# A change to a kernel

A Trainium2 kernel in raw Bass. Each change is traced through the code before it is run; then its result is given, and at the end why.

## The inputs

The reference program's inputs, by name, type and shape:

~~~text
x: float32 [32, 64, 256]
ctx_2048: float32 [32, 64, 256]
mask_1xSxS2_ff0: float32 [1, 64, 64]
L0_attn_Wq: float32 [256, 256]
L0_attn_Wk: float32 [256, 128]
L0_attn_Wv: float32 [256, 128]
L0_attn_Wo: float32 [256, 256]
L0_attn_lam_q1: float32 [8]
L0_attn_lam_k1: float32 [8]
L0_attn_lam_q2: float32 [8]
L0_attn_lam_k2: float32 [8]
L0_attn_g: float32 [16]
L0_xattn_W: float32 [64, 64]
L0_ffn_select_weight: float32 [8, 256, 8]
L0_ffn_select_mean_diff: float32 [8, 256]
L0_ffn_imp_center: float32 [8]
L0_ffn_imp_slope: float32 [8]
L0_ffn_lora_update: float32 [8, 256, 8]
L0_ffn_lora_degen: float32 [8, 256, 8]
L0_ffn_bias_w: float32 [8, 256]
L0_ffn_debias_w: float32 [8, 256]
L1_attn_A_log: float32 [32]
L1_attn_D: float32 [32]
L1_attn_B_w: float32 [64, 256]
L1_attn_B_b: float32 [64]
L1_attn_C_w: float32 [64, 256]
L1_attn_C_b: float32 [64]
L1_attn_dt_w: float32 [32, 256]
L1_attn_dt_b: float32 [32]
L1_attn_out_w: float32 [256, 256]
L1_attn_out_b: float32 [256]
L1_xattn_Wq: float32 [256, 2048]
L1_xattn_bq: float32 [2048]
L1_xattn_Wk: float32 [256, 512]
L1_xattn_bk: float32 [512]
L1_xattn_Wv: float32 [256, 512]
L1_xattn_bv: float32 [512]
L1_xattn_Wo: float32 [2048, 256]
L1_xattn_qn_w: float32 [128]
L1_xattn_kn_w: float32 [128]
L1_ffn_Wg: float32 [8, 256, 256]
L1_ffn_Wu: float32 [8, 256, 256]
L1_ffn_Wd: float32 [8, 256, 256]
L1_ffn_Ga: float32 [2, 256, 64]
L1_ffn_Gb: float32 [2, 64, 256]
L1_ffn_Ua: float32 [2, 256, 64]
L1_ffn_Ub: float32 [2, 64, 256]
L1_ffn_Da: float32 [2, 256, 64]
L1_ffn_Db: float32 [2, 64, 256]
L1_ffn_Wr: float32 [256, 8]
L1_ffn_temperature: float32 [1]
~~~

## The kernel

This version passes the check below. Parts that the changes do not touch are left out, as marked.

~~~python
import math
from contextlib import ExitStack
import numpy as np
import concourse.bass as bass
from concourse import mybir
F32 = mybir.dt.float32
F32R = mybir.dt.float32r
BF16 = mybir.dt.bfloat16
ALU = mybir.AluOpType
ACT = mybir.ActivationFunctionType
AX = mybir.AxisListType
P = 128
BATCH, SEQ, E = 32, 64, 256
TILES = BATCH * SEQ // P
# ... lines 15 to 22 left out
        self.nc, self.ctx, self.dram = nc, ctx, dram
        self.psum = ctx.enter_context(nc.psum_tensor("psum", [P, 8, 512], F32))
# ... lines 25 to 28 left out
    def sb(self, name, shape, dtype=F32):
        return self.ctx.enter_context(self.nc.sbuf_tensor(name, shape, dtype))
    def sem(self, name):
        self.semaphores.append(self.nc.alloc_semaphore(name=name))
        return self.semaphores[-1]
# ... lines 34 to 44 left out
        sb = lambda name, shape: scope.enter_context(nc.sbuf_tensor(f"{stage}_{name}", shape, F32))
        self.core = core
        self.sum2, self.half = sb("sum2", [P, TILES]), sb("half", [P, TILES])
# ... lines 48 to 76 left out
class FirstRows:
    PARTS = 4
    def __init__(self, core):
        self.core = core
# ... lines 81 to 87 left out
        core = self.core
# ... lines 89 to 92 left out
        core = self.core
# ... lines 94 to 98 left out
D_HEADS, D_KV_HEADS, D_HD = 16, 8, 8
# ... lines 100 to 102 left out
def differential_attention(core):
    nc, dram, ps, ident = core.nc, core.dram, core.psum, core.ident
    with ExitStack() as scope:
        sb = lambda name, shape, dt=F32: scope.enter_context(nc.sbuf_tensor(f"da_{name}", shape, dt))
        sem = lambda name: core.sem(f"da_{name}")
# ... lines 108 to 123 left out
        values = sb("values", [P, 2, D_KV_HEADS, 64])
# ... lines 125 to 133 left out
        loaded = sem("loaded")
        consts_set, lam_ready, lam_dots, lam_exps, wo_scaled, lam_steps = (
            sem(n) for n in ("consts_set", "lam_ready", "lam_dots", "lam_exps", "wo_scaled", "lam_steps"))
# ... lines 137 to 146 left out
        def pipeline(eng, turn):
            first, last = 1, TILES - 3
# ... lines 149 to 154 left out
        def started(t, first):
            return not isinstance(t, int) or t >= first
# ... lines 157 to 243 left out
        def _(dve):
# ... lines 245 to 251 left out
            heads = ps[:, 6:8, :].rearrange("p r (g c) -> p r g c", c=64)
            sums = [heads[:, r, :, 0:34].rearrange("p g (h d) -> p g h d", d=17)[:, :, :, D_DV] for r in range(2)]
            weighted = [heads[:, r, :, 0:34].rearrange("p g (h d) -> p g h d", d=17)[:, :, :, 0:D_DV] for r in range(2)]
            pair = lambda a: a.rearrange("p (g h) -> p g h", h=2)
# ... lines 256 to 437 left out
C_HEADS, C_HD = 8, 8
PARTS = 3
STACK = PARTS * C_HD
# ... lines 441 to 443 left out
RING = 4
V_COLS = 32
SELU_SCALE, SELU_ALPHA = 1.0507009873554805, 1.6732632423543772
def feature_attention(core):
    nc, dram, ps, ident = core.nc, core.dram, core.psum, core.ident
    with ExitStack() as scope:
        sb = lambda name, shape, dt=F32: scope.enter_context(nc.sbuf_tensor(f"fa_{name}", shape, dt))
        sem = lambda name: core.sem(f"fa_{name}")
# ... lines 452 to 461 left out
        values = sb("values", [P, RING, 2, 2 * C_HEADS, V_COLS])
# ... lines 463 to 473 left out
        loaded, ones_loaded, consts_set, cleared_values, scaled_rstd = (sem(n) for n in ("loaded", "ones_loaded", "consts_set", "cleared_values", "scaled_rstd"))
# ... lines 475 to 487 left out
        def pipeline(eng, turn):
            first, last = 1, TILES - 3
# ... lines 490 to 498 left out
        def started(t, first):
            return not isinstance(t, int) or t >= first
        @block.sync
        def _(sp):
# ... lines 503 to 508 left out
            def load(t, slot, round):
# ... lines 510 to 513 left out
                of = dram["q_parts"][:, groups, :].rearrange("r g f -> r (g f)")
                sp.dma_start(q_stack[0:PARTS * STACK, slot].rearrange("p b h f -> p (b h f)"),
                             of[:, None].to_broadcast([STACK, PARTS, 2 * C_HEADS * E])).then_inc(stacked[slot], 16)
                first = dram["k_parts"][0:STACK, groups, :].rearrange("r g f -> r (g f)")
                row = first.ap[0][0]
                of = bass.AP(first.tensor, first.offset, [[row, STACK], [C_HD * row, PARTS], [1, 2 * C_HEADS * E]])
# ... lines 520 to 702 left out
        def _(pe):
# ... lines 704 to 725 left out
            def mix(tile, slot, b, half):
                pe.wait_ge(exp_done, 8 * tile + (4 * b + 2 * half + 2))
                if half == 0:
                    if b or started(tile, 1):
                        pe.wait_ge(mixed_ready, 2 * tile + b)
                    pe.wait_ge(values_ready, tile + 1)
                for k in range(2):
                    for c in range(4):
                        h = 4 * half + c
                        done = nc.tensor.matmul(ps[32 * c:32 * c + 32, 6, half * E:(half + 1) * E], values[:, slot, k, 8 * b + h, :],
                                                probs[:, h // 2, h % 2, k, :], start=(k == 0), stop=(k == 1), skip_group_check=True)
                done.then_inc(mixed_done, 1)
# ... lines 738 to 750 left out
            def turn(t, ring, rounds, valid):
                def heads(b, g):
# ... lines 753 to 806 left out
F_N, F_S, F_H = 8, 8, 8
# ... lines 808 to 812 left out
def selected_update(core):
    nc, dram, ps, ident = core.nc, core.dram, core.psum, core.ident
    with ExitStack() as scope:
        sb = lambda name, shape, dt=F32: scope.enter_context(nc.sbuf_tensor(f"ff_{name}", shape, dt))
        sem = lambda name: core.sem(f"ff_{name}")
# ... lines 818 to 821 left out
        center, slope, first = sb("center", [P, F_N]), sb("slope", [P, F_N]), sb("first", [P, F_N])
# ... lines 823 to 827 left out
        raw, dist, gate, hot = (sb(name, [P, TILES, F_N]) for name in ("raw", "dist", "gate", "hot"))
# ... lines 829 to 832 left out
        loaded, zeroed, shift_step, shift_psum, shift_ready = (sem(n) for n in ("loaded", "zeroed", "shift_step", "shift_psum", "shift_ready"))
# ... lines 834 to 839 left out
        def pipeline(eng, turn, before):
            first, last = 2, TILES - before
# ... lines 842 to 850 left out
        def started(t, first):
            return not isinstance(t, int) or t >= first
# ... lines 853 to 1014 left out
LEVELS = SEQ.bit_length() - 1
S_GROUP = 4
S_GROUPS = TILES // S_GROUP
def state_space(core, staged):
    nc, dram, ps, ident = core.nc, core.dram, core.psum, core.ident
    with ExitStack() as scope:
        sb = lambda name, shape, dt=F32: scope.enter_context(nc.sbuf_tensor(f"ss_{name}", shape, dt))
        sem = lambda name: core.sem(f"ss_{name}")
# ... lines 1023 to 1041 left out
        weights_loaded, loaded, next_weights = (sem(n) for n in ("weights_loaded", "loaded", "next_weights"))
# ... lines 1043 to 1052 left out
        XT_BANK, SCORES_BANK, DT_BANK, SPANS_BANK = 0, 3, 4, 6
# ... lines 1054 to 1057 left out
        def pipeline(eng, turn, before):
            first = 3
# ... lines 1060 to 1068 left out
        def started(t, first):
            return not isinstance(t, int) or t >= first
# ... lines 1071 to 1107 left out
        def _(act):
            act.preload_act_table_set(EXP_LN)
            ln.on_scalar(act)
            def keep_xT(g):
# ... lines 1112 to 1114 left out
                for c in range(KC):
                    nc.scalar.copy(xT[:, g % 2, c], ps[:, XT_BANK + c, :]).then_inc(xT_ready, 1)
            def biased_bc(g):
# ... lines 1118 to 1120 left out
                nc.scalar.activation(bc[:, g % 2], ps[:, bc_bank(g), :], ACT.Identity, bias=bias_bc[:]).then_inc(bc_ready, 1)
            def softplus_tail(g):
# ... lines 1123 to 1125 left out
                nc.scalar.activation(dt_tail[:, of_group(g)], dt_tail[:, of_group(g)], ACT.Ln, bias=1.0).then_inc(tail_log, 1)
            def keep_scores(g):
                act.wait_ge(scored, g + 1)
                nc.scalar.copy(scoresT[:, of_group(g)].rearrange("p t q -> p (t q)"), ps[:, SCORES_BANK, :]).then_inc(scores_ready, 1)
# ... lines 1130 to 1142 left out
            act.wait_ge(loaded, LOADS)
# ... lines 1144 to 1159 left out
            def turn(t, place, valid):
                if valid(t):
                    act.wait_ge(y_psum, t + 1)
                    nc.scalar.copy(yT[:, place(0)], ps[:, 6, 0:E]).then_inc(yT_ready, 1)
            pipeline(act, turn, 2)
        @block.vector
        def _(dve):
# ... lines 1167 to 1189 left out
            def own_terms(g):
                dve.wait_ge(scores_ready, g + 1)
                nc.vector.tensor_tensor(same[:], scoresT[:, of_group(g)], ident[:, None, :].to_broadcast([P, S_GROUP, P]), ALU.mult).then_inc(own_step, 1)
# ... lines 1193 to 1200 left out
            def decayed_steps(g):
                dve.wait_ge(decay_ready, 2 * g + 2)
                nc.vector.tensor_tensor(decay_dt[:, of_group(g)], decay[:, of_group(g)],
                                        dt[:, of_group(g), None, :].to_broadcast([P, S_GROUP, LEVELS, S_HEADS]), ALU.mult).then_inc(decay_dt_ready, 1)
# ... lines 1205 to 1216 left out
            dve.wait_ge(loaded, LOADS)
# ... lines 1218 to 1235 left out
            def turn(t, place, valid):
                if valid(t):
# ... lines 1238 to 1240 left out
                    nc.vector.tensor_tensor(outputs[:].rearrange("p m (h d) -> p m h d", d=S_HD),
                                            ps[:, 3 * place(0):3 * place(0) + 3, :].rearrange("p k (m h d) -> p (k m) h d", m=2, d=S_HD),
                                            decay[:, t, :, :, None].to_broadcast([P, LEVELS, S_HEADS, S_HD]), ALU.mult).then_inc(outputs_ready, 1)
# ... lines 1244 to 1257 left out
        def _(pe):
# ... lines 1259 to 1288 left out
            def span(g):
# ... lines 1290 to 1292 left out
                for m in range(LEVELS):
                    k, at = SPANS_BANK + m // (LEVELS // 2), m % (LEVELS // 2)
# ... lines 1295 to 1302 left out
            pe.wait_ge(loaded, LOADS)
# ... lines 1304 to 1314 left out
            def turn(t, place, valid):
# ... lines 1316 to 1337 left out
                if valid(t):
                    pe.wait_ge(own_ready, t + 1)
                    pe.wait_ge(sums_ready, t + 1)
                    if isinstance(t, int) and t == 0:
                        pe.wait_ge(decay_ready, 2 * S_GROUPS)
                    for c in range(KC):
                        columns = slice(c * P, (c + 1) * P)
                        y = ps[:, 6, columns]
                        nc.tensor.matmul(y, own_rows[:, place(0), columns], ident[:], start=True, stop=False)
                        for m in range(LEVELS // 2):
                            done = nc.tensor.matmul(y, sums[:, place(0), m, columns], ident[:], start=False, stop=(m == LEVELS // 2 - 1))
                    done.then_inc(y_psum, 1)
            pipeline(pe, turn, 2)
G_HEADS, G_KV, G_HD = 16, 4, 128
G_GROUP = G_HEADS // G_KV
Q_COLS, KV_COLS = G_HEADS * G_HD, G_KV * G_HD
G_CHUNK = Q_COLS // G_KV
def three_passes(nc, out, lhsT, rhs, start, stop):
    for k, (i, j) in enumerate(((0, 0), (1, 0), (0, 1))):
        done = nc.tensor.matmul(out, lhsT[i], rhs[j], start=start and k == 0, stop=stop and k == 2)
    return done
def grouped_attention(core, raw):
    nc, dram, ps, ident = core.nc, core.dram, core.psum, core.ident
    with ExitStack() as scope:
        sb = lambda name, shape, dt=F32: scope.enter_context(nc.sbuf_tensor(f"ga_{name}", shape, dt))
        sem = lambda name: core.sem(f"ga_{name}")
        ln = RowNorm(core, "ga", scope)
        w_q_high, w_q_low = sb("w_q_high", [P, KC, Q_COLS], F32R), sb("w_q_low", [P, KC, Q_COLS], F32R)
# ... lines 1366 to 1372 stand in the diff
        xn, ctxT_k, ctxT_v = sb("xn", [P, E]), sb("ctxT_k", [P, KC, P]), sb("ctxT_v", [P, KC, P])
        ctxT_high, ctxT_low = sb("ctxT_high", [P, KC, P], F32R), sb("ctxT_low", [P, KC, P], F32R)
        xT_high, xT_low = sb("xT_high", [P, E], F32R), sb("xT_low", [P, E], F32R)
        q, q_scaled = sb("q", [P, Q_COLS]), sb("q_scaled", [P, Q_COLS])
        q_sum, q_log, q_inv = sb("q_sum", [P, G_HEADS]), sb("q_log", [P, G_HEADS]), sb("q_inv", [P, G_HEADS])
# ... lines 1378 to 1392 stand in the diff
        q_psum, q_ready, squares_ready, q_sums, q_logs, q_invs, q_scaled_ready, qT_psum, qT_ready = (
# ... lines 1394 to 1407 stand in the diff
            for t in range(-2, first):
                turn(t, lambda k: 0 <= k < TILES)
            with eng.Fori(first, last) as t:
                turn(t, lambda k: True)
            for t in range(last, TILES + 1):
                turn(t, lambda k: 0 <= k < TILES)
        def started(t, first):
            return not isinstance(t, int) or t >= first
        @block.sync
        def _(sp):
# ... lines 1418 to 1424 stand in the diff
            def turn(t, valid):
                if valid(t + 1):
# ... lines 1427 to 1429 left out
                if valid(t):
                    if started(t, 1):
                        sp.wait_ge(v_psum, t)
                    sp.dma_start(ctxT_v[:], ctx_rows[:, :, bass.ts(t, P)]).then_inc(ctx_v_ready, 16)
                if isinstance(t, int) and t == -1:
                    sp.wait_ge(w_q_split, KC + 1)
                    sp.dma_start(raw[:].rearrange("p (h e) -> p h e", e=E), chunked(dram["ga_w_o"])).then_inc(w_o_loaded, 16)
            pipeline(sp, turn)
            sp.wait_ge(ctx_v_ready, 16 * TILES)
# ... lines 1439 to 1448 stand in the diff
                    columns = slice(HALF * G_HD * half, HALF * G_HD * (half + 1))
                    pool.wait_ge(q_invs, 2 * t + (half + 3))
                    nc.gpsimd.tensor_tensor(q_scaled[:, columns].rearrange("p (h d) -> p h d", d=G_HD), q[:, columns].rearrange("p (h d) -> p h d", d=G_HD),
                                            q_inv[:, heads, None].to_broadcast([P, HALF, G_HD]), ALU.mult).then_inc(q_scaled_ready, 1)
                if valid(t):
                    pool.wait_ge(ctx_highs, t + 1)
                    nc.gpsimd.tensor_tensor(ctxT_low[:], ctxT_v[:], ctxT_high[:].bitcast(F32), ALU.subtract).then_inc(ctx_lows, 1)
                if valid(t + 1):
                    scale_queries(0)
                    pool.wait_ge(k_highs, t + 2)
                    nc.gpsimd.tensor_tensor(k_low[:], k_squares[:], k_high[:].bitcast(F32), ALU.subtract).then_inc(k_lows, 1)
                    scale_queries(1)
                if isinstance(t, int) and t == -2:
                    pool.wait_ge(w_q_highs, 2)
                    nc.gpsimd.tensor_tensor(w_q_low[:, 1, Q_COLS // 2:], raw[:, KC * Q_COLS - Q_COLS // 2:],
                                            w_q_high[:, 1, Q_COLS // 2:].bitcast(F32), ALU.subtract).then_inc(w_q_split, 1)
                if isinstance(t, int) and t == -1:
# ... lines 1466 to 1472 stand in the diff
            act.preload_act_table_set(EXP_LN)
            ln.on_scalar(act)
            act.wait_ge(w_q_highs, 1)
            nc.scalar.copy(w_q_high[:, 1], raw[:, Q_COLS:]).then_inc(w_q_highs, 1)
# ... lines 1477 to 1479 left out
            def query_rms(n, half):
                heads = slice(HALF * half, HALF * (half + 1))
                act.wait_ge(q_sums, 2 * n + (half + 1))
                nc.scalar.activation(q_log[:, heads], q_sum[:, heads], ACT.Ln, bias=rms_eps[:], scale=1.0 / G_HD).then_inc(q_logs, 1)
# ... lines 1484 to 1497 stand in the diff
                    act.wait_ge(ctx_v_ready, 16 * t + 16)
                    nc.scalar.copy(ctxT_high[:], ctxT_v[:]).then_inc(ctx_highs, 1)
# ... lines 1500 to 1516 left out
                if valid(t + 1):
                    act.wait_ge(k_psum, t + 2)
                    for j in range(G_KV):
                        done = nc.scalar.activation(k_raw[:, j * P:(j + 1) * P], ps[:, 2, j * P:(j + 1) * P], ACT.Identity, bias=bias_k[:, j:j + 1])
# ... lines 1521 to 1524 left out
                    nc.scalar.copy(k_high[:], k_squares[:]).then_inc(k_highs, 1)
                    query_rms(t + 1, 1)
                    act.wait_ge(k_sums, t + 2)
                    nc.scalar.activation(k_log[:], ps[:, 2, :], ACT.Ln, bias=rms_eps[:], scale=1.0 / G_HD).then_inc(k_logs, 1)
                    act.wait_ge(k_logs, t + 2)
                    nc.scalar.activation(k_inv[:], k_log[:], ACT.Exp, scale=-0.5).then_inc(k_invs, 1)
                if valid(t):
                    act.wait_ge(probsT_psum, t + 1)
                    nc.scalar.copy(probsT_high[:].rearrange("p (b c) -> p b c", b=2), ps[:, 4:6, :]).then_inc(probsT_highs, 1)
                def take_queries(g):
                    act.wait_ge(qT_psum, 4 * t + (g + 5))
                    nc.scalar.copy(qT[:, 4 * g:4 * g + 4].rearrange("p h t -> p (h t)"), ps[:, g % 2, :]).then_inc(qT_ready, 1)
# ... lines 1537 to 1539 left out
                if valid(t + 2):
                    act.wait_ge(xT_psum, t + 3)
                    nc.scalar.copy(xT_high[:], ps[:, 2, 0:E]).then_inc(xT_highs, 1)
                if valid(t + 1):
                    take_queries(2)
                    take_queries(3)
# ... lines 1546 to 1556 stand in the diff
            ln.on_vector(dve)
            nc.vector.memset(ones[:].bitcast(F32), 1.0)
            nc.vector.memset(rms_eps[:], RMS_EPS).then_inc(consts_set, 1)
# ... lines 1560 to 1566 stand in the diff
            def biased(n, g):
                dve.wait_ge(q_psum, 4 * n + (g + 1))
                nc.vector.tensor_tensor(q[:, g * G_CHUNK:(g + 1) * G_CHUNK], ps[:, g % 2, :], bias_q[:, g * G_CHUNK:(g + 1) * G_CHUNK],
                                        ALU.add).then_inc(q_ready, 1)
            def query_sums(n, half):
                columns = slice(HALF * G_HD * half, HALF * G_HD * (half + 1))
                dve.wait_ge(squares_ready, 4 * n + (2 * half + 2))
                nc.vector.tensor_reduce(q_sum[:, HALF * half:HALF * (half + 1)], q_scaled[:, columns].rearrange("p (h d) -> p h d", d=G_HD),
# ... lines 1575 to 1583 stand in the diff
                                        ALU.subtract).then_inc(w_q_split, 1)
            def gains():
                dve.wait_ge(loaded, LOADS)
                nc.vector.scalar_tensor_tensor(gain[:], gain_q[:], float(np.float32(1.0) / np.sqrt(np.float32(G_HD))), gain_k[:],
                                               ALU.mult, ALU.mult).then_inc(consts_set, 1)
                dve.wait_ge(consts_set, 2)
            def turn(t, valid):
                if isinstance(t, int) and t == -1:
# ... lines 1592 to 1601 stand in the diff
                if valid(t + 2):
                    ln.normalise(xn[:], t + 2).then_inc(xn_ready, 1)
                if valid(t):
                    if isinstance(t, int) and t == 0:
                        dve.wait_ge(w_v_split, 1)
                    dve.wait_ge(turned, t + 1)
                    nc.vector.tensor_tensor(probs[:], ps[:, 6:8, :].rearrange("p k (h s) -> p (k h) s", s=SEQ),
# ... lines 1609 to 1619 stand in the diff
                    query_sums(t + 1, 0)
                if isinstance(t, int) and t == -1:
                    dve.wait_ge(w_o_loaded, 16)
                    nc.vector.tensor_copy(w_o_high[:], raw[:].rearrange("p (h e) -> p h e", e=E)).then_inc(w_o_highs, 1)
# ... lines 1624 to 1628 left out
                if valid(t - 1):
                    mixed_low(t - 1, 2)
                    mixed_low(t - 1, 3)
# ... lines 1632 to 1645 left out
                if valid(t):
                    dve.wait_ge(probsT_highs, t + 1)
                    nc.vector.tensor_tensor(probsT_low[:].rearrange("p (b c) -> p b c", b=2), ps[:, 4:6, :],
                                            probsT_high[:].rearrange("p (b c) -> p b c", b=2).bitcast(F32), ALU.subtract).then_inc(probsT_lows, 1)
                if valid(t + 2):
                    dve.wait_ge(xT_highs, t + 3)
# ... lines 1652 to 1662 stand in the diff
        def _(pe):
            def query(n, g):
                if g >= 2:
                    pe.wait_ge(q_ready, 4 * n + (g - 1))
                for c in range(KC):
                    rows, columns = slice(c * P, (c + 1) * P), slice(g * G_CHUNK, (g + 1) * G_CHUNK)
# ... lines 1669 to 1681 stand in the diff
                    pe.wait_ge(kT_ready, t + 1)
                    if started(t, 1):
                        pe.wait_ge(probsT_lows, t)
                    for j in range(G_KV):
                        pe.wait_ge(qT_ready, 4 * t + (j + 1))
                        for b in range(2):
                            half = slice(SEQ * b, SEQ * b + SEQ)
                            done = nc.tensor.matmul(ps[half, 4 + j // 2, (j % 2) * E:(j % 2 + 1) * E], kT[:, j * P + SEQ * b:j * P + SEQ * b + SEQ],
                                                    qT[:, 4 * j:4 * j + 4, SEQ * b:SEQ * b + SEQ], start=True, stop=True)
                    done.then_inc(scored, 1)
                if valid(t + 1):
                    if isinstance(t, int) and t == -1:
# ... lines 1694 to 1697 left out
                if valid(t):
                    pe.wait_ge(scoresT_ready, t + 1)
                    if started(t, 1):
                        pe.wait_ge(x_ready, t)
# ... lines 1702 to 1717 stand in the diff
                        pe.wait_ge(loaded, LOADS)
                        pe.wait_ge(consts_set, 2)
                    pe.wait_ge(ctx_k_ready, 16 * t + 32)
                    for j in range(G_KV):
                        for c in range(KC):
                            done = nc.tensor.matmul(ps[:, 2, j * P:(j + 1) * P], w_k[:, c, j * P:(j + 1) * P], ctxT_k[:, c],
# ... lines 1724 to 1734 stand in the diff
                            for weight in (w_o_high, w_o_low):
                                nc.tensor.matmul(ps[:, 6, 0:E], mixedT_high[:, h], weight[:, h], start=(h == 0 and weight is w_o_high), stop=False)
                    for j in range(G_KV):
                        pe.wait_ge(mixed_lows, 4 * t + (j - 3))
                        for h in range(4 * j, 4 * j + 4):
                            done = nc.tensor.matmul(ps[:, 6, 0:E], mixedT_low[:, h], w_o_high[:, h], start=False, stop=(h == G_HEADS - 1))
                    done.then_inc(out_psum, 1)
                if valid(t):
                    pe.wait_ge(probs_ready, t + 1)
                    if started(t, 1):
                        pe.wait_ge(mixed_lows, 4 * t)
                    for j in range(G_HEADS // 2):
# ... lines 1747 to 1753 left out
                def turn_queries(g):
# ... lines 1755 to 1759 left out
                    for h in range(4 * g, 4 * g + 4):
                        done = nc.tensor.transpose(ps[:, g % 2, (h % 4) * P:(h % 4 + 1) * P], q_scaled[:, h * G_HD:(h + 1) * G_HD], ident[:])
# ... lines 1762 to 1771 left out
                    done.then_inc(xT_psum, 1)
                if valid(t):
                    if isinstance(t, int) and t == 0:
# ... lines 1775 to 1781 stand in the diff
                    done.then_inc(v_psum, 1)
                if valid(t + 1):
                    turn_queries(2)
                    turn_queries(3)
            pipeline(pe, turn)
M_EXPERTS, M_FF = 8, 256
# ... lines 1788 to 1792 left out
def mixture(core):
    nc, dram, ps, ident = core.nc, core.dram, core.psum, core.ident
    with ExitStack() as scope:
        sb = lambda name, shape, dt=F32: scope.enter_context(nc.sbuf_tensor(f"mo_{name}", shape, dt))
        sem = lambda name: core.sem(f"mo_{name}")
        ln = RowNorm(core, "mo", scope)
        RAW, RING, LAG, MATRICES = 2, 2, 2, 3
# ... lines 1800 to 1802 left out
        raw = sb("raw", [P, RAW, MATRICES, KC, M_FF])
        w_high, w_low = (sb(name, [P, RING, MATRICES, KC, M_FF], F32R) for name in ("w_high", "w_low"))
        w_route = sb("w_route", [P, KC, M_EXPERTS])
        temperature, first = sb("temperature", [P, 1]), sb("first", [P, M_EXPERTS])
# ... lines 1807 to 1817 left out
        loaded, lora_loaded, xn_ready, xT_psum, xT_ready, xT_highs, xT_lows, routed, logits_ready, route_step, inverted = (
            sem(n) for n in ("loaded", "lora_loaded", "xn_ready", "xT_psum", "xT_ready", "xT_highs", "xT_lows", "routed",
# ... lines 1820 to 1835 left out
        def _(sp):
            def load_expert(e):
# ... lines 1838 to 1841 left out
                for k, name in enumerate(("gate", "up", "down")):
                    sp.dma_start(raw[:, e % RAW, k], chunked(dram[f"mo_w_{name}"][M_ORDER[e]])).then_inc(raw_loaded[e % RAW], 16)
            load_expert(0)
            for out, src in ((w_route[:], chunked(dram["mo_w_route"])), (temperature[:], dram["mo_temperature"].to_broadcast([P, 1])),
                             (first[:], dram["ff_first"])):
                sp.dma_start(out, src).then_inc(loaded, 16)
# ... lines 1848 to 1857 left out
        def _(pool):
            def x_low(p):
                pool.wait_ge(xT_highs, p + 1)
                pool.wait_ge(xT_ready, p + 1)
                nc.gpsimd.tensor_tensor(xT_low[:, p], xT[:, p % 4], xT_high[:, p].bitcast(F32), ALU.subtract).then_inc(xT_lows, 1)
            def add_lora(e):
                x = M_ORDER[e]
                for k in range(MATRICES):
                    pool.wait_ge(raw_loaded[e % RAW], EXPERT_LOADS * (e // RAW + 1))
                    pool.wait_ge(fold_kept, MATRICES * x + (k + 1))
                    nc.gpsimd.tensor_tensor(raw[:, e % RAW, k], raw[:, e % RAW, k], lora[:, x, k], ALU.add).then_inc(folded, 1)
            def weights_low(e):
                for k in range(MATRICES):
                    pool.wait_ge(w_highs, MATRICES * e + (k + 1))
                    nc.gpsimd.tensor_tensor(w_low[:, e % RING, k], raw[:, e % RAW, k], w_high[:, e % RING, k].bitcast(F32),
                                            ALU.subtract).then_inc(w_lows, 1)
# ... lines 1874 to 1880 left out
        def _(act):
            act.preload_act_table_set(EXP_LN)
            ln.on_scalar(act)
            def keep_xT(p):
# ... lines 1885 to 1888 left out
                nc.scalar.copy(xT[:, p % 4].rearrange("p c t -> p (c t)"), ps[:, TURN_BANK + p % 2, :]).then_inc(xT_ready, 1)
            def weight_high(e, k):
# ... lines 1891 to 1896 left out
                nc.scalar.copy(w_high[:, e % RING, k], raw[:, e % RAW, k]).then_inc(w_highs, 1)
            def keep_fold(j):
                act.wait_ge(folded_psum, j + 1)
                nc.scalar.copy(lora[:, j // MATRICES, j % MATRICES].rearrange("p c f -> p (c f)"), ps[:, TURN_BANK + j % 2, :]).then_inc(fold_kept, 1)
            def hold(s):
                act.wait_ge(down_psum, s + 1)
                nc.scalar.copy(held[:, s], ps[:, HELD_BANK, :]).then_inc(held_ready, 1)
            def middle_high(j):
                act.wait_ge(mid_ready, j + 1)
                nc.scalar.copy(mid_high[:, j // FT % 4, j % FT], mid[:, j % 4]).then_inc(mid_highs, 1)
# ... lines 1907 to 1912 left out
            for s in range(STEPS):
# ... lines 1914 to 1923 left out
                if s == 3:
                    act.wait_ge(routed, PAIRS)
                    nc.scalar.copy(logits[:], ps[:, LOGITS_BANK, 0:TILES * M_EXPERTS].rearrange("p (t e) -> p t e", t=TILES)).then_inc(logits_ready, 1)
# ... lines 1927 to 1944 left out
        def _(dve):
# ... lines 1946 to 1956 left out
            def first_low(k):
                dve.wait_ge(w_highs, k + 1)
                nc.vector.tensor_tensor(w_low[:, 0, k], raw[:, 0, k], w_high[:, 0, k].bitcast(F32), ALU.subtract).then_inc(first_lows, 1)
            def route(part):
                if part == 0:
                    dve.wait_ge(loaded, 3 * 16)
# ... lines 1963 to 1968 left out
                if part == 1:
# ... lines 1970 to 1974 left out
                    nc.vector.tensor_scalar(dist[:], gate[:], ZONE_CENTER, None, ALU.subtract).then_inc(route_step, 1)
# ... lines 1976 to 1980 left out
                if part == 2:
# ... lines 1982 to 1994 left out
                    nc.vector.tensor_tensor(rank[:], rank[:], every(first), ALU.mult).then_inc(route_step, 1)
                    dve.wait_ge(route_step, 12)
                    nc.vector.tensor_reduce(best[:], rank[:], AX.X, ALU.max).then_inc(route_step, 1)
                if part == 3:
# ... lines 1999 to 2007 left out
                    nc.vector.tensor_tensor(rank[:], rank[:], every(first), ALU.mult).then_inc(route_step, 1)
# ... lines 2009 to 2046 left out
            def middle_low(j):
                place = (slice(None), j // FT % 4, j % FT)
                dve.wait_ge(mid_highs, j + 1)
                nc.vector.tensor_tensor(mid_low[place], mid[:, j % 4], mid_high[place].bitcast(F32), ALU.subtract).then_inc(mid_lows, 1)
# ... lines 2051 to 2100 left out
        def _(pe):
# ... lines 2102 to 2111 left out
            def route_x(p):
                if p == 0:
                    pe.wait_ge(loaded, 3 * 16)
# ... lines 2115 to 2133 left out
            def widen(s):
# ... lines 2135 to 2141 left out
                for f in range(FT):
# ... lines 2143 to 2145 left out
                    for k in (GATE, UP):
                        for c in range(KC):
                            columns = slice(f * P, (f + 1) * P)
# ... lines 2149 to 2194 left out
def decoder(nc, dram):
    with ExitStack() as ctx:
        for name, count in (("q_parts", PARTS), ("k_parts", K_PARTS)):
            dram[name] = nc.dram_tensor(name, (count * C_HD, BATCH * C_HEADS, E), BF16, kind="Internal").ap()
        core = Core(nc, ctx, dram)
# ... lines 2200 to 2218 left out
def layout(inputs):
    a = {k: np.asarray(v) for k, v in inputs.items()}
    f32 = np.float32
    halves = a["L0_attn_Wq"].reshape(E, D_HEADS, 2, D_HD)
# ... lines 2223 to 2225 left out
    tri = np.where(np.arange(SEQ)[None, :] <= np.arange(SEQ)[:, None], 0.0, MASKED).astype(f32)
    out = {
        "x": a["x"].reshape(BATCH * SEQ, E),
        "ctx": a["ctx_2048"].reshape(BATCH * SEQ, E),
# ... lines 2230 to 2240 left out
    w_out = np.zeros((2, SEQ, 2, SEQ), f32)
    for b in range(2):
        w_out[b, :, b] = a["L0_xattn_W"].T
    out["fa_w_out"] = w_out.reshape(P, P)
    out["fa_ones"] = np.ones((PARTS, RING * 2 * C_HEADS * E), f32)
    spread = lambda v: np.broadcast_to(v[None], (P, v.shape[0]))
    out["ff_w_in"] = np.concatenate([a["L0_ffn_select_weight"].transpose(1, 0, 2).reshape(E, F_SEL), a["L0_ffn_select_mean_diff"].T,
                                     a["L0_ffn_lora_update"].transpose(1, 0, 2).reshape(E, F_UPD)], axis=1)
    out["ff_debias"] = a["L0_ffn_debias_w"].T
    out["ff_w_back"] = np.concatenate([a["L0_ffn_lora_degen"].transpose(0, 2, 1).reshape(F_UPD, E), a["L0_ffn_bias_w"],
# ... lines 2251 to 2253 left out
    out["ss_w_bc"] = np.concatenate([a["L1_attn_B_w"].T, a["L1_attn_C_w"].T], axis=1)
    out["ss_bias_bc"] = np.concatenate([a["L1_attn_B_b"], a["L1_attn_C_b"]])[:, None]
    out["ss_w_dt"], out["ss_w_out"] = a["L1_attn_dt_w"].T, a["L1_attn_out_w"].T
# ... lines 2257 to 2261 left out
        half = 1 << level
        pivot = col // (2 * half) * (2 * half) + half - 1
        spans.append(((col <= pivot) & (row > col) & (row <= pivot)) | ((col > pivot) & (row > pivot) & (row <= col)))
        pairs.append((row // (2 * half) == col // (2 * half)) & (row <= pivot) & (col > pivot))
    out["ss_spans"], out["ss_pairs"] = np.stack(spans, axis=1).astype(f32), np.stack(pairs, axis=1).astype(f32)
# ... lines 2267 to 2273 stand in the diff
    out["mo_w_route"], out["mo_temperature"] = a["L1_ffn_Wr"], a["L1_ffn_temperature"][None]
    out["mo_w_gate"], out["mo_w_up"], out["mo_w_down"] = a["L1_ffn_Wg"], a["L1_ffn_Wu"], a["L1_ffn_Wd"]
    out["mo_lora_a"] = np.stack([a["L1_ffn_" + n].transpose(2, 0, 1) for n in ("Ga", "Ua", "Da")], axis=1)
# ... lines 2277 to 2281 left out
def kernel(**inputs):
# ... lines 2283 to 2286 left out
    dram = {n: nc.dram_tensor(f"in_{n}", v.shape, mybir.dt.from_np(v.dtype), kind="ExternalInput").ap() for n, v in arrays.items()}
    dram["out"] = nc.dram_tensor("out", (BATCH * SEQ, E), F32, kind="ExternalOutput").ap()
    decoder(nc, dram)
    result = run_bass_kernel_spmd(nc, [{f"in_{n}": v for n, v in arrays.items()}], core_ids=[0])
    return result.results[0]["out"].reshape(BATCH, SEQ, E)
~~~

## The check

Each version is built for the chip and then run in the instruction-level simulator with its race detector on. The run must end, and the outputs must be finite and agree with the reference within bounds. A version can fail by a data race, a semaphore race, a deadlock, NaN or inf, wrong values, a read of memory that it has not written, or a refusal by the build. The simulator fills memory that was never written with NaN and refuses most reads of bytes that still belong to an earlier tile.

## Change 1, to the kernel above

~~~diff
--- before.py
+++ after.py
@@ -1366,7 +1366,7 @@
         w_o_high, w_o_low = sb("w_o_high", [P, G_HEADS, E], F32R), sb("w_o_low", [P, G_HEADS, E], F32R)
         w_k = sb("w_k", [P, KC, KV_COLS])
         w_v_high, w_v_low = sb("w_v_high", [P, KC, KV_COLS], F32R), sb("w_v_low", [P, KC, KV_COLS], F32R)
-        bias_q, bias_v, bias_k = sb("bias_q", [P, Q_COLS]), sb("bias_v", [P, KV_COLS]), sb("bias_k", [P, G_KV])
+        bias_q, bias_v, bias_k = sb("bias_q", [P, Q_COLS]), sb("bias_v", [P, G_KV]), sb("bias_k", [P, G_KV])
         gain_q, gain_k, gain = sb("gain_q", [P, 1]), sb("gain_k", [P, 1]), sb("gain", [P, 1])
         mask = sb("mask", [P, SEQ])
         ones, rms_eps = sb("ones", [P, P], F32R), sb("rms_eps", [P, 1])
@@ -1378,15 +1378,14 @@
         qT = sb("qT", [P, G_HEADS, P])
         k_raw, k_squares, k_log, k_inv, kT = (sb(name, [P, KV_COLS]) for name in ("k_raw", "k_squares", "k_log", "k_inv", "kT"))
         k_high, k_low = sb("k_high", [P, KV_COLS], F32R), sb("k_low", [P, KV_COLS], F32R)
-        values = sb("values", [P, KV_COLS])
-        values_high, values_low = sb("values_high", [P, 2, KV_COLS], F32R), sb("values_low", [P, 2, KV_COLS], F32R)
+        values_high, values_low = sb("values_high", [P, KV_COLS], F32R), sb("values_low", [P, KV_COLS], F32R)
         scoresT = sb("scoresT", [P, G_HEADS * SEQ])
         probs = sb("probs", [P, G_HEADS, SEQ])
         w_v = probs[:].rearrange("p (c h) s -> p c (h s)", c=KC)
         top, total, inv = sb("top", [P, G_HEADS]), sb("total", [P, G_HEADS]), sb("inv", [P, G_HEADS])
         probsT_high, probsT_low = sb("probsT_high", [P, G_HEADS * SEQ], F32R), sb("probsT_low", [P, G_HEADS * SEQ], F32R)
         mixedT_high, mixedT_low = sb("mixedT_high", [P, G_HEADS, P], F32R), sb("mixedT_low", [P, G_HEADS, P], F32R)
-        loaded, w_o_loaded, consts_set, zeroed = (sem(n) for n in ("loaded", "w_o_loaded", "consts_set", "zeroed"))
+        loaded, w_o_loaded, consts_set = (sem(n) for n in ("loaded", "w_o_loaded", "consts_set"))
         w_q_highs, w_q_split, w_o_highs, w_o_split = (sem(n) for n in ("w_q_highs", "w_q_split", "w_o_highs", "w_o_split"))
         ctx_k_ready, ctx_v_ready, xn_ready, xT_psum, xT_highs, xT_ready = (
             sem(n) for n in ("ctx_k_ready", "ctx_v_ready", "xn_ready", "xT_psum", "xT_highs", "xT_ready"))
@@ -1394,14 +1393,17 @@
             sem(n) for n in ("q_psum", "q_ready", "squares_ready", "q_sums", "q_logs", "q_invs", "q_scaled_ready", "qT_psum", "qT_ready"))
         k_psum, k_ready, k_squared, k_highs, k_lows, k_sums, k_logs, k_invs, kT_ready = (
             sem(n) for n in ("k_psum", "k_ready", "k_squared", "k_highs", "k_lows", "k_sums", "k_logs", "k_invs", "kT_ready"))
-        w_v_highs, w_v_split, ctx_highs, ctx_lows, v_psum, v_ready, v_highs, v_lows = (
-            sem(n) for n in ("w_v_highs", "w_v_split", "ctx_highs", "ctx_lows", "v_psum", "v_ready", "v_highs", "v_lows"))
+        w_v_highs, w_v_split, ctx_highs, ctx_lows, v_psum, v_highs, v_lows = (
+            sem(n) for n in ("w_v_highs", "w_v_split", "ctx_highs", "ctx_lows", "v_psum", "v_highs", "v_lows"))
         scored, scoresT_ready, turned, masked, top_ready, shifted, exp_done, totals, inv_ready, probs_ready = (
             sem(n) for n in ("scored", "scoresT_ready", "turned", "masked", "top_ready", "shifted", "exp_done", "totals", "inv_ready", "probs_ready"))
         probsT_psum, probsT_highs, probsT_lows, mixed_psum, mixed_highs, mixed_lows, out_psum, x_ready, stats_done = (
             sem(n) for n in ("probsT_psum", "probsT_highs", "probsT_lows", "mixed_psum", "mixed_highs", "mixed_lows", "out_psum", "x_ready", "stats_done"))
         LOADS = 9 * 16
         HALF = G_HEADS // 2
+        W_O_PIECES = G_HEADS // 2
+        def mixed_of(j):
+            return ps[:, 4:6, (j % 2) * E:(j % 2 + 1) * E].rearrange("p b (h t) -> p b h t", h=G_GROUP)
         block = scope.enter_context(nc.Block())
         def pipeline(eng, turn):
             first, last = 1, TILES - 2
@@ -1418,7 +1420,7 @@
             ctx_rows = chunked(dram["ctxT"])
             for out, src in ((bias_q[:], dram["ga_bias_q"].to_broadcast([P, Q_COLS])),
                              (w_k[:], chunked(dram["ga_w_k"])), (w_v, chunked(dram["ga_w_v"])),
-                             (bias_v[:], dram["ga_bias_v"].to_broadcast([P, KV_COLS])), (bias_k[:], dram["ga_bias_k"]),
+                             (bias_v[:], dram["ga_bias_v"]), (bias_k[:], dram["ga_bias_k"]),
                              (gain_q[:], dram["ga_gain_q"]), (gain_k[:], dram["ga_gain_k"]),
                              (mask[0:SEQ], dram["mask"]), (mask[SEQ:P], dram["mask"])):
                 sp.dma_start(out, src).then_inc(loaded, 16)
@@ -1439,10 +1441,11 @@
             sp.wait_ge(loaded, LOADS)
         @block.gpsimd
         def _(pool):
-            nc.gpsimd.memset(values_high[:].bitcast(F32), 0.0).then_inc(zeroed, 1)
-            pool.wait_ge(zeroed, 1)
-            nc.gpsimd.memset(values_low[:].bitcast(F32), 0.0).then_inc(zeroed, 1)
-            pool.wait_ge(zeroed, 2)
+            def w_o_lows(first, last):
+                for piece in range(first, last):
+                    heads = slice(2 * piece, 2 * piece + 2)
+                    nc.gpsimd.tensor_tensor(w_o_low[:, heads], raw[:].rearrange("p (h e) -> p h e", e=E)[:, heads],
+                                            w_o_high[:, heads].bitcast(F32), ALU.subtract).then_inc(w_o_split, 1)
             def turn(t, valid):
                 def scale_queries(half):
                     heads = slice(HALF * half, HALF * (half + 1))
@@ -1466,7 +1469,9 @@
                     pool.wait_ge(w_v_highs, 1)
                     nc.gpsimd.tensor_tensor(w_v_low[:], w_v, w_v_high[:].bitcast(F32), ALU.subtract).then_inc(w_v_split, 1)
                     pool.wait_ge(w_o_highs, 1)
-                    nc.gpsimd.tensor_tensor(w_o_low[:], raw[:].rearrange("p (h e) -> p h e", e=E), w_o_high[:].bitcast(F32), ALU.subtract).then_inc(w_o_split, 1)
+                    w_o_lows(0, 2)
+                if isinstance(t, int) and t == 0:
+                    w_o_lows(2, W_O_PIECES)
             pipeline(pool, turn)
         @block.scalar
         def _(act):
@@ -1484,14 +1489,13 @@
                 act.wait_ge(q_logs, 2 * n + (half + 1))
                 nc.scalar.activation(q_inv[:, heads], q_log[:, heads], ACT.Exp, scale=-0.5).then_inc(q_invs, 1)
             def take_mixed(n, j):
-                act.wait_ge(mixed_psum, 4 * n + (j + 1))
-                nc.scalar.copy(mixedT_high[:, 4 * j:4 * j + 4].rearrange("p h (b t) -> p b h t", b=2),
-                               ps[:, 4 + j % 2, :].rearrange("p (b h t) -> p b h t", b=2, h=G_GROUP)).then_inc(mixed_highs, 1)
+                act.wait_ge(mixed_psum, 2 * n + (j // 2 + 1))
+                nc.scalar.activation(mixedT_high[:, 4 * j:4 * j + 4].rearrange("p h (b t) -> p b h t", b=2), mixed_of(j),
+                                     ACT.Identity, bias=bias_v[:, j:j + 1]).then_inc(mixed_highs, 1)
             def turn(t, valid):
                 if isinstance(t, int) and t == -1:
                     act.wait_ge(loaded, LOADS)
                     act.wait_ge(consts_set, 1)
-                    act.wait_ge(zeroed, 2)
                 if valid(t):
                     act.wait_ge(scored, t + 1)
                     nc.scalar.copy(scoresT[:].rearrange("p (b c) -> p b c", b=2), ps[:, 4:6, :]).then_inc(scoresT_ready, 1)
@@ -1546,11 +1550,8 @@
                 if isinstance(t, int) and t == -1:
                     nc.scalar.copy(w_v_high[:], w_v).then_inc(w_v_highs, 1)
                 if valid(t):
-                    act.wait_ge(v_ready, t + 1)
-                    for b in range(2):
-                        half = slice(SEQ * b, SEQ * b + SEQ)
-                        done = nc.scalar.copy(values_high[half, b, :], values[half])
-                    done.then_inc(v_highs, 1)
+                    act.wait_ge(v_psum, t + 1)
+                    nc.scalar.copy(values_high[:], ps[:, 3, :]).then_inc(v_highs, 1)
             pipeline(act, turn)
         @block.vector
         def _(dve):
@@ -1560,7 +1561,6 @@
             nc.vector.tensor_copy(w_q_high[:, 0], raw[:, 0:Q_COLS]).then_inc(w_q_highs, 1)
             dve.wait_ge(w_q_highs, 1)
             nc.vector.tensor_tensor(w_q_low[:, 0], raw[:, 0:Q_COLS], w_q_high[:, 0].bitcast(F32), ALU.subtract).then_inc(w_q_split, 1)
-            dve.wait_ge(zeroed, 2)
             dve.wait_ge(ln.ready, 1)
             dve.sem_inc(x_ready, 1)
             across = lambda a: a[:, :, None].to_broadcast([P, G_HEADS, SEQ])
@@ -1575,9 +1575,10 @@
                                         AX.X, ALU.add).then_inc(q_sums, 1)
             def mixed_low(n, j):
                 dve.wait_ge(mixed_highs, 4 * n + (j + 1))
-                halves = [half[:, G_GROUP * j:G_GROUP * (j + 1)].rearrange("p h (b t) -> p b h t", b=2) for half in (mixedT_high, mixedT_low)]
-                nc.vector.tensor_tensor(halves[1], ps[:, 4 + j % 2, :].rearrange("p (b h t) -> p b h t", b=2, h=G_GROUP),
-                                        halves[0].bitcast(F32), ALU.subtract).then_inc(mixed_lows, 1)
+                for b in range(2):
+                    high, low = (half[:, G_GROUP * j:G_GROUP * (j + 1), SEQ * b:SEQ * (b + 1)] for half in (mixedT_high, mixedT_low))
+                    done = nc.vector.scalar_tensor_tensor(low, mixed_of(j)[:, b], bias_v[:, j:j + 1], high.bitcast(F32), ALU.add, ALU.subtract)
+                done.then_inc(mixed_lows, 1)
             def split_rest():
                 dve.wait_ge(w_q_highs, 2)
                 nc.vector.tensor_tensor(w_q_low[:, 1, 0:Q_COLS // 2], raw[:, Q_COLS:Q_COLS + Q_COLS // 2], w_q_high[:, 1, 0:Q_COLS // 2].bitcast(F32),
@@ -1592,10 +1593,7 @@
                     gains()
                 if valid(t - 1):
                     dve.wait_ge(v_highs, t)
-                    for b in range(2):
-                        half = slice(SEQ * b, SEQ * b + SEQ)
-                        done = nc.vector.tensor_tensor(values_low[half, b, :], values[half], values_high[half, b, :].bitcast(F32), ALU.subtract)
-                    done.then_inc(v_lows, 1)
+                    nc.vector.tensor_tensor(values_low[:], ps[:, 3, :], values_high[:].bitcast(F32), ALU.subtract).then_inc(v_lows, 1)
                 if valid(t + 1):
                     biased(t + 1, 0)
                     biased(t + 1, 1)
@@ -1609,11 +1607,12 @@
                                             mask[:, None, :].to_broadcast([P, G_HEADS, SEQ]), ALU.add).then_inc(masked, 1)
                     dve.wait_ge(masked, t + 1)
                     nc.vector.tensor_reduce(top[:], probs[:], AX.X, ALU.max).then_inc(top_ready, 1)
+                if valid(t - 1):
+                    mixed_low(t - 1, 0)
+                    mixed_low(t - 1, 1)
+                if valid(t):
                     dve.wait_ge(top_ready, t + 1)
                     nc.vector.tensor_tensor(probs[:], probs[:], across(top), ALU.subtract).then_inc(shifted, 1)
-                if valid(t - 1):
-                    mixed_low(t - 1, 0)
-                    mixed_low(t - 1, 1)
                 if valid(t + 1):
                     biased(t + 1, 2)
                     biased(t + 1, 3)
@@ -1652,11 +1651,6 @@
                     nc.vector.tensor_tensor(xT_low[:], ps[:, 2, 0:E], xT_high[:].bitcast(F32), ALU.subtract).then_inc(xT_ready, 1)
                 if isinstance(t, int) and t == -2:
                     split_rest()
-                if valid(t):
-                    dve.wait_ge(v_psum, t + 1)
-                    if started(t, 1):
-                        dve.wait_ge(v_lows, t)
-                    nc.vector.tensor_tensor(values[:], ps[:, 3, :], bias_v[:], ALU.add).then_inc(v_ready, 1)
             pipeline(dve, turn)
             dve.wait_ge(stats_done, TILES)
         @block.tensor
@@ -1669,13 +1663,15 @@
                     done = three_passes(nc, ps[:, g % 2, :], (xT_high[:, rows], xT_low[:, rows]), (w_q_high[:, c, columns], w_q_low[:, c, columns]),
                                         start=(c == 0), stop=(c == KC - 1))
                 done.then_inc(q_psum, 1)
-            def mix(n, j):
-                if j >= 2:
-                    pe.wait_ge(mixed_lows, 4 * n + (j - 1))
-                for b in range(2):
-                    of, columns = slice(j * G_HD, (j + 1) * G_HD), slice(j * E, (j + 1) * E)
-                    done = three_passes(nc, ps[:, 4 + j % 2, b * E:(b + 1) * E], (values_high[:, b, of], values_low[:, b, of]),
-                                        (probsT_high[:, columns], probsT_low[:, columns]), start=True, stop=True)
+            def mix(n, pair):
+                if pair:
+                    pe.wait_ge(mixed_lows, 4 * n + 2)
+                for j in (2 * pair, 2 * pair + 1):
+                    of, columns, at = slice(j * G_HD, (j + 1) * G_HD), slice(j * E, (j + 1) * E), slice((j % 2) * E, (j % 2 + 1) * E)
+                    for k, (value, prob) in enumerate(((values_high, probsT_high), (values_low, probsT_high), (values_high, probsT_low))):
+                        for b in range(2):
+                            half = slice(SEQ * b, SEQ * b + SEQ)
+                            done = nc.tensor.matmul(ps[:, 4 + b, at], value[half, of], prob[half, columns], start=(k == 0), stop=(k == 2))
                 done.then_inc(mixed_psum, 1)
             def turn(t, valid):
                 if valid(t):
@@ -1702,16 +1698,14 @@
                     for j in range(G_HEADS // 2):
                         done = nc.tensor.transpose(ps[:, 6 + j // 4, (j % 4) * P:(j % 4 + 1) * P], scoresT[:, j * P:(j + 1) * P], ident[:])
                     done.then_inc(turned, 1)
+                if valid(t - 1):
+                    pe.wait_ge(v_lows, t)
+                    pe.wait_ge(probsT_lows, t)
+                    mix(t - 1, 0)
                 if valid(t + 1):
                     query(t + 1, 2)
                     query(t + 1, 3)
                 if valid(t - 1):
-                    pe.wait_ge(v_lows, t)
-                    pe.wait_ge(probsT_lows, t)
-                    if valid(t):
-                        pe.wait_ge(scoresT_ready, t + 1)
-                        pe.wait_ge(masked, t + 1)
-                    mix(t - 1, 0)
                     mix(t - 1, 1)
                 if valid(t + 1):
                     if isinstance(t, int) and t == -1:
@@ -1724,11 +1718,8 @@
                                                     start=(c == 0), stop=(c == KC - 1))
                     done.then_inc(k_psum, 1)
                 if valid(t - 1):
-                    mix(t - 1, 2)
-                    mix(t - 1, 3)
-                if valid(t - 1):
                     if isinstance(t, int) and t == 1 or not isinstance(t, int):
-                        pe.wait_ge(w_o_split, 1)
+                        pe.wait_ge(w_o_split, W_O_PIECES)
                     for j in range(G_KV):
                         pe.wait_ge(mixed_highs, 4 * t + (j - 3))
                         for h in range(4 * j, 4 * j + 4):
@@ -1775,7 +1766,7 @@
                         pe.wait_ge(w_v_split, 1)
                     pe.wait_ge(ctx_lows, t + 1)
                     if started(t, 1):
-                        pe.wait_ge(v_ready, t)
+                        pe.wait_ge(v_lows, t)
                     for c in range(KC):
                         done = three_passes(nc, ps[:, 3, :], (ctxT_high[:, c], ctxT_low[:, c]), (w_v_high[:, c], w_v_low[:, c]),
                                             start=(c == 0), stop=(c == KC - 1))
@@ -2267,7 +2258,7 @@
     out["ctxT"] = out["ctx"].T
     for name in ("q", "k", "v", "o"):
         out["ga_w_" + name] = a["L1_xattn_W" + name]
-    out["ga_bias_q"], out["ga_bias_v"] = a["L1_xattn_bq"][None], a["L1_xattn_bv"][None]
+    out["ga_bias_q"], out["ga_bias_v"] = a["L1_xattn_bq"][None], a["L1_xattn_bv"].reshape(G_KV, G_HD).T
     out["ga_bias_k"] = a["L1_xattn_bk"].reshape(G_KV, G_HD).T
     out["ga_gain_q"], out["ga_gain_k"] = a["L1_xattn_qn_w"][:, None], a["L1_xattn_kn_w"][:, None]
     out["mask"] = a["mask_1xSxS2_ff0"][0]
~~~

### Trace

1. Hunks in order.
 - `bias_v` shrinks from [P, 512] to [P, G_KV]. `values` is removed. `values_high/low` drop their `2` axis.
 - Semaphores `zeroed` and `v_ready` go. `W_O_PIECES = 8` and `mixed_of(j)` (banks 4 and 5, columns (j%2)*256) are added.
 - SP loads `bias_v` directly. Pool drops its memsets and splits `w_o_low` into eight pieces, two at t=-1 and six at t=0.
 - ACT: `take_mixed` adds the bias and counts `mixed_psum` by pairs, and `values_high` is copied from bank 3.
 - DVE: `mixed_low` becomes two `scalar_tensor_tensor`, `values_low` reads bank 3, `mixed_low` 0 and 1 move before `shifted`, and the `values` add is gone.
 - PE: `mix` works by pair with K=64 matmuls. Pair 0 precedes the queries, pair 1 follows them. The waits on `scoresT_ready` and `masked` go, the v matmul waits on `v_lows`, and `w_o_split` waits 8.
 - Host: `ga_bias_v` becomes `.reshape(G_KV, G_HD).T`.

2. Is moving the bias past the mix valid? The old result for head group j is the sum of p*(v+b). `probs_ready` precedes the transposes, and `inv` normalises, so each row sums to 1 up to rounding and the bias survives unchanged. `mixedT` has d on partitions and `of = slice(j * G_HD, ...)`, so the bias is element j*128+d, which is `bias_v[d, j]`. The host transpose gives [128, 4]. Values agree.

3. `mix`, pair 0: j=0 writes bank 4 (b=0, rows 0-63) and bank 5 (b=1, rows 64-127), columns 0-255. The three products are high·high, low·high, high·low, with start at k=0 and stop at k=2. j=1 does the same at columns 256-511. Its start clears the has_written bits of banks 4 and 5 again, but j=0 is complete, and the Trainium skill's PSUM page says the bits are cleared, not the data. Inside one bank no two groups are open together.

4. Do two row tiles meet in one bank? Rows 0-63 always go to bank 4 and rows 64-127 always to bank 5, so the PSUM page's warning on row tiles is respected. Both operands start on the same partition, 0 or 64. The former zero halves of `values_high` are no longer read, so dropping the memsets leaves no unwritten bytes: ACT writes all [P, 512] and DVE all of `values_low`.

5. Were banks 4 and 5 free before pair 0? At turn t PE has passed `pe.wait_ge(scoresT_ready, t + 1)` before the score transposes, so ACT's copy is done. For t=TILES there are no scores, and `probsT_lows` at t covers the last reader. Pair 1 overwrites both banks and waits `mixed_lows` 4n+2, which means lows 0 and 1, and through them highs 0 and 1. The next writer, the probability transposes, waits `mixed_lows` 4t. Ordered.

6. The removed `masked` wait protected bank 6, where the output projection writes `ps[:, 6, 0:E]` after DVE's mask add. What replaces it? DVE now runs mask add, `dve.wait_ge(masked, t + 1)`, reduce, then `mixed_low(t-1, 0)` and `mixed_low(t-1, 1)`. PE's pair 1 waits 4(t-1)+2 before the projection. At t=5 that is 18, reachable only after `masked` reached 6. That wait supplies the edge.

7. Bank 3: v of tile t is written, ACT copies it on `v_psum` t+1, and DVE subtracts at turn t+1 on `v_highs`. The next v waits `v_lows` t. For t=1 that is 1, given by DVE at the start of its turn 1. `values_high` is overwritten at the end of ACT's turn t, and its `v_psum` comes from PE after pair 1 of t-1 in program order. `values_low` of tile t-1 is written after DVE's own `mixed_low(t-2, 3)`, which needs `mixed_psum` 2(t-2)+2. Both WARs close.

8. Counts: `take_mixed(n, j)` waits 2n+1 for j=0,1 and 2n+2 for j=2,3, and PE gives one per pair. `mixed_low` gives one per j, on the second of two in-order instructions. `w_o_split` gets 2 at t=-1 and 6 at t=0, and PE's 8 is reached before its first use at t=1. No other printed line increments it. `LOADS` stays nine transfers.

9. Operands: `scalar_tensor_tensor` has one PSUM tensor, one [P,1] SBUF scalar and one SBUF tensor, each [P,4,64]. That is within the one-PSUM-input rule. The activation has [P,2,4,64] on both sides and `bias_v[:, j:j + 1]`, loaded before ACT's wait on LOADS. DVE passes `gains()` first, which waits on the same count.

10. Deadlock: DVE now asks for `mixed_highs` before issuing `shifted`. Would ACT sit in the exponential, waiting for `shifted`, ahead of `take_mixed`? Those ACT calls are in left-out lines, so it cannot be closed. PE's side is sound: pair 0 needs only `v_lows` and `probsT_lows`, both earlier on DVE, and query 2 needs `q_ready` 4n+1, given before the mask add.

11. ACT against DVE in PSUM: `take_mixed(n, 1)` waits only for `mixed_psum`, already met by pair 0, while `mixed_low(n, 0)` starts at `mixed_highs` 4n+1. The first reads banks 4 and 5 columns 256-511, the second the same banks at columns 0-255. Formerly j=0 and j=1 had different banks. No printed line orders them. The PSUM page says that on the chip even two reads by two engines in one bank and quadrant collide. The bytes are disjoint and both are reads, so as a memory race there is no writer in it. Whether the check reports two reads is not shown.

12. Weighing: values, counts, PSUM reuse and operand rules close. Two things stay open: the unseen ACT order (step 10) and the read pair (step 11). The riskiest new access with a writer is the projection over bank 6, closed by `pe.wait_ge(mixed_lows, 4 * n + 2)` together with DVE's mask add standing before `mixed_low`. The forecast is a pass, with a bank conflict as the main alternative and a deadlock behind it.

Verdict before the run: it passes the check (chance of passing: 64 in 100).

### Result

The version failed with a data race.

~~~text
PsumBankConflict: PSUM bank conflict (core 0): DVE READ(psum) and the earlier Activation READ(psum) both use PSUM bank 4, partitions 0-31, and nothing orders them: the earlier instruction is Activation instruction #759 and engine DVE is only synchronized with Activation instructions through #758.
Prior Instruction I-6586 : ACT Activation wait:S[ga_mixed_psum]>=R[Activation_tmp_6581] out=[dt.float32r@ga_mixedT_high_set+512:[[2048, 128], [64, 2], [128, 4], [1, 64]]] in=[dt.float32@psum_set+2304:[[4096, 128], [512, 2], [1, 256]], dt.float32@ga_bias_v_set+1:[[4, 128], [1, 1]], 1, 0] func=ActivationFunctionType.Identity  update:S[ga_mixed_highs]++1
Current Instruction I-6863 : DVE TensorScalarPtr wait:S[ga_mixed_highs]>=R[DVE_tmp_6860] out=[dt.float32r@ga_mixedT_low_set:[[2048, 128], [128, 4], [1, 64]]] in=[dt.float32@psum_set+2048:[[4096, 128], [1, 256]], dt.float32@ga_bias_v_set:[[4, 128], [1, 1]], dt.float32@ga_mixedT_high_set:[[2048, 128], [128, 4], [1, 64]]] op0=AluOpType.add reverse0=False op1=AluOpType.subtract reverse1=False apply_transpose=False is_tensor_scalar_addr=False is_scalar_tensor_tensor=True is_tensor_tensor_scan=False negate_second_output=False 
~~~

## Trying a fix

Step 11 found it: Activation #759 is `take_mixed(n, 1)` (`bias_v` column 1, PSUM offset 2304), the DVE read is `mixed_low(n, 0)` (offset 2048), synchronized only through #758. Each `mixed_low` must wait for both highs of its pair, so pair 1 is mended too.

~~~diff
--- before.py
+++ after.py
@@ -1575,5 +1575,5 @@
                                         AX.X, ALU.add).then_inc(q_sums, 1)
             def mixed_low(n, j):
-                dve.wait_ge(mixed_highs, 4 * n + (j + 1))
+                dve.wait_ge(mixed_highs, 4 * n + (2 * (j // 2) + 2))
                 for b in range(2):
                     high, low = (half[:, G_GROUP * j:G_GROUP * (j + 1), SEQ * b:SEQ * (b + 1)] for half in (mixedT_high, mixedT_low))
~~~

DVE now waits for 4n+2 before lows 0 and 1, and for 4n+4 before lows 2 and 3, so ACT has left banks 4 and 5. PE refills them only after lows 0 and 1. The new risk is a deadlock if ACT, between two highs of one pair, waits for later DVE work. Numbers #758 and #759 suggest highs 0 and 1 are adjacent; highs 2 and 3 rest on left-out lines. A fault hidden by the first also remains possible, but a pass is likelier. Chance of passing: 80 in 100.

The patched version passed the check.

The run confirms that the order is enough and that no deadlock follows; the patched version was not run on a chip. It cures the fault and keeps the whole change, giving up only the overlap of a pair's first DVE subtract with its second ACT copy. The wait for group 2 changed in the same line, so no run tested it alone. That ACT's copies of that pair are adjacent was a guess at left-out lines.

## Why change 1 failed

The rule is the one on the Trainium skill's PSUM page: two engines on one bank and quadrant at the same time collide even when both only read, and read disjoint columns.

Before the change `ps[:, 4 + j % 2, :]` gave neighbouring groups separate banks, and PE's wait `4 * n + (j - 1)` held back the refill of a bank until it was read. So a wait on one group's copy was enough.

The page measured error 1004 and wrong data for overlapping reads, so a chip would be harmed whenever the two overlap.

The trace in hindsight. Step 11 found the exact pair and cited the rule that covers read against read; it left open only whether the check reports two reads. Step 12 drew the wrong conclusion: it forecast a pass and took as the riskiest access one "with a writer", although the rule needs no writer. It should have ranked this pair first.

The deadlock left open in step 10 is no fault: the patched version keeps the same DVE order with a stricter wait, and its run ended. The remark there about left-out ACT lines was fair.

To carry over. When a change spreads tiles that had a PSUM bank each over shared banks, recheck every pair of engines per bank and quadrant, reads against reads included. A wait that counts one tile's copy does not cover the neighbour's later copy in the same bank.
